# A change to a kernel

A Trainium2 kernel in raw Bass. Each change is traced through the code before it is run; then its result is given, and at the end why.

## The inputs

From the reference program:

~~~python
kernel_name = 'mk_adj_ffn_d1_adj_r2_e5c3f9'
_drawn_inputs = setup_inputs
def setup_inputs(seed: int=0):
    np.random.seed(seed)
    _w = jnp.asarray
    def _rec_inputs():
        import jax
        import jax.numpy as jnp
        _gk = jax.random.key(seed)
        x = -0.0002928 + 1 * jax.random.normal(jax.random.fold_in(_gk, 1), (2048, 512), jnp.float32)
        _w = (1.0 + jnp.arange(2048, dtype=jnp.float32)) ** (-0.5)
        _w = _w / _w.mean()
        _pij = jnp.clip(0.0078125 * _w[:, None] * _w[None, :], 0.0, 1.0)
        _a = jax.random.uniform(jax.random.fold_in(_gk, 2), (2048, 2048)) < _pij
        _af = _a.astype(jnp.float32)
        adj = _af
        return (x, adj)
    x, adj = _rec_inputs()
    def _L0_gnn_setup():
        import jax, jax.numpy as jnp
        import numpy as np
        N = 2048
        D_IN = 512
        H = 16
        DH = D_IN // H
        ALPHA = 0.2
        MASK_VAL = -65500.0
        key = jax.random.key(seed)
        ks = jax.random.split(key, 7)
        x = jax.random.normal(ks[0], (N, D_IN), dtype=jnp.float32)
        adj = jax.random.randint(ks[1], (N, N), 0, 2).astype(jnp.float32)
        s = 1.0 / np.sqrt(D_IN)
        W_seq = jax.random.normal(ks[2], (D_IN, D_IN), dtype=jnp.float32) * s
        a1 = jax.random.normal(ks[3], (DH,), dtype=jnp.float32) / np.sqrt(DH)
        a2 = jax.random.normal(ks[4], (DH,), dtype=jnp.float32) / np.sqrt(DH)
        W_out = jax.random.normal(ks[5], (D_IN, D_IN), dtype=jnp.float32) * s
        b_out = jax.random.normal(ks[6], (D_IN,), dtype=jnp.float32) * 0.01
        return {'x': x, 'adj': adj, 'W_seq': W_seq, 'a1': a1, 'a2': a2, 'W_out': W_out, 'b_out': b_out}
    _L0_gnn_all = _L0_gnn_setup()
    _L0_gnn_in = {k: v for k, v in _L0_gnn_all.items() if k in ('W_seq', 'a1', 'a2', 'W_out', 'b_out')}
    del _L0_gnn_all
    def _L0_ffn_setup():
        import jax, jax.numpy as jnp
        import numpy as np
        NUM_EXPERTS = 8
        CAPACITY_FACTOR = 1.0
        key = jax.random.key(seed)
        k1, k2, k3, k4 = jax.random.split(key, 4)
        B, S, D, E, F = (8, 1024, 512, NUM_EXPERTS, 2048)
        x = jax.random.normal(k1, (B, S, D), dtype=jnp.float32)
        router_w = jax.random.normal(k2, (D, E), dtype=jnp.float32) * D ** (-0.5)
        w1 = jax.random.normal(k3, (E, D, F), dtype=jnp.float32) * D ** (-0.5)
        w2 = jax.random.normal(k4, (E, F, D), dtype=jnp.float32) * F ** (-0.5)
        return {'x': x, 'router_w': router_w, 'w1': w1, 'w2': w2}
    _L0_ffn_all = _L0_ffn_setup()
    _L0_ffn_in = {k: v for k, v in _L0_ffn_all.items() if k in ('router_w', 'w1', 'w2')}
    del _L0_ffn_all
    return {'x': x, 'adj': adj, 'L0_gnn_W_seq': _L0_gnn_in['W_seq'], 'L0_gnn_a1': _L0_gnn_in['a1'], 'L0_gnn_a2': _L0_gnn_in['a2'], 'L0_gnn_W_out': _L0_gnn_in['W_out'], 'L0_gnn_b_out': _L0_gnn_in['b_out'], 'L0_ffn_router_w': _L0_ffn_in['router_w'], 'L0_ffn_w1': _L0_ffn_in['w1'], 'L0_ffn_w2': _L0_ffn_in['w2']}
def setup_inputs(seed=0):
    import zlib
    import numpy as np
    out = dict(_drawn_inputs(seed))
    spreads = {}
    factors = {'L0_gnn_b_out': 4.136}
    for name, (base, spread) in spreads.items():
        noise = np.random.default_rng([zlib.crc32(name.encode()), seed]).standard_normal(out[name].shape)
        drawn = base * np.exp(spread * noise) if base else spread * noise
        out[name] = jnp.asarray(drawn.astype(out[name].dtype))
    for name, factor in factors.items():
        out[name] = (out[name] * factor).astype(out[name].dtype)
    return out
~~~

## The kernel

This version passes the check below. Parts that the changes do not touch are left out, as marked.

~~~python
from contextlib import ExitStack
import concourse.bass as bass
from concourse import mybir
ALU = mybir.AluOpType
ACT = mybir.ActivationFunctionType
AX = mybir.AxisListType
F32 = mybir.dt.float32
BF16 = mybir.dt.bfloat16
F16 = mybir.dt.float16
I32 = mybir.dt.int32
U8 = mybir.dt.uint8
F8 = mybir.dt.float8e4
U32 = mybir.dt.uint32
F32R = mybir.dt.float32r
P = 128
EPS = 1e-5
ALPHA = 0.2
LO = 2048.0
SHIFT = 256.0
STEEP = 2.0 ** 100
EDGE = 112.0
OFF = 4096
DVE_TILES = (2, 5, 8, 11, 14)
def live(t, back, tiles):
    return not isinstance(t, int) or 0 <= t - back < tiles
def wait(eng, sem, count):
    if not isinstance(count, int) or count > 0:
        eng.wait_ge(sem, count)
class Steps:
    def __init__(self, eng, sem):
        self.eng, self.sem, self.base, self.n = eng, sem, 0, 0
    def done(self, ins):
        ins.then_inc(self.sem, 1)
        self.n += 1
        self.eng.wait_ge(self.sem, self.base + self.n)
def in_pairs(eng, tiles, first, last, body, steps=None, per=0, by=2):
    for t in range(first):
        body(t, t % by)
    loops = (tiles - first) // by
    if steps:
        start, steps.n, before = steps.base, 0, steps.n
        start = start + before
    with eng.Fori(0, loops) as i:
        for k in range(by):
            if steps:
                steps.base, steps.n = start + i * (by * per) + k * per, 0
            body(i * by + (first + k), k)
            assert not steps or steps.n == per, (steps.n, per)
    if steps:
        steps.base, steps.n = start + loops * by * per, 0
    for t in range(tiles, last):
        body(t, t % by)
def gnn_moe(nc, x, adj, W_seq, a1, a2, W_out, b_out, router_w, w1, w2, out):
    N, D = x.shape
    DH = a1.shape[0]
    H = D // DH
    E, _, F = w1.shape
    C = N // E
    T = N // P
    DK = D // P
    FT = F // P
    CT = C // P
    GP = FT // 2
    WC = 4
    FC = FT // WC
    DC = DH + 1
    VC = 2 * DC
    ROW = D + 4
    ACT_TILES = [j for j in range(T) if j not in DVE_TILES]
    ROW_LOADS = 4
    XB = 4
    NT, NM = 11, 8
    assert len(ACT_TILES) % NT == 0 and T % NM == 0
    s1T_dram = nc.dram_tensor("s1T_dram", (H, N), F32, kind="Internal").ap()
    slots_dram = nc.dram_tensor("slots_dram", (E * C, ROW), F32, kind="Internal").ap()
    with ExitStack() as ctx:
        def sem(name):
            return ctx.enter_context(nc.semaphore(name))
        CONST = 14336
        SIZE = 212608
        arena = ctx.enter_context(nc.sbuf_tensor("arena", [P, SIZE // 4], F32))
        cursor = [0]
        start_of = {}
        def at(offset, name, shape, dt):
            size = {F32: 4, F32R: 4, I32: 4, U32: 4, BF16: 2, F16: 2, U8: 1, F8: 1}[dt]
            n = size
            for s in shape[1:]:
                n *= s
            start_of[name] = offset
            cursor[0] = offset + (n + 31) // 32 * 32
            assert cursor[0] <= SIZE, (name, cursor[0])
            return nc.alloc_sbuf_tensor_at(name, shape, dt, offset=ARENA + offset)
        def after(name, shape, dt):
            return at(cursor[0], name, shape, dt)
        ARENA = 16512
        ident = at(0, "ident", [P, P], F32)
        ident_b = after("ident_b", [P, P], BF16)
        ones = after("ones", [H, P], F32)
        ones_b = after("ones_b", [P, P], BF16)
        earlier_b = after("earlier_b", [P, P], BF16)
        a_bc = after("a_bc", [P, 2, DH], F32)
        scores = after("scores", [P, T, 2 * H], F32)
        uu = after("uu", [P, H, T, 2], F32)
        uuV = after("uuV", [P, H, T, 2], F32)
        AA = after("AA", [P, H, T, 2], F32)
# ... lines 106 to 118 left out
        lonely = after("lonely", [P, 2], F32)
        router_sb = after("router_sb", [P, DK, E], F32)
        rden = after("rden", [P, 2, H], F32)
        logits = after("logits", [P, T, E], F32)
# ... lines 123 to 127 left out
        assert cursor[0] <= CONST, cursor[0]
        wout_sb = at(CONST, "wout_sb", [P, DK, D], F32)
        bout_bc = after("bout_bc", [P, D], F32)
        MAIN = cursor[0]
        adjT = at(MAIN, "adjT", [P, T, N], U8)
        above = [after(f"above{k}", [P, N], U8) for k in range(len(DVE_TILES))]
        relus = [after(f"relu{k}", [P, N], F8) for k in range(NT)]
# ... lines 135 to 137 left out
        both = after("both", [P, T, VC], F32)
        seq = after("seq", [P, T, D], F32)
        a_row = [after(f"a_row{k}", [P, N], F32) for k in range(2)]
        a_row_end = cursor[0]
        masks = [at(SIZE - (NM - k) * N, f"mask{k}", [P, N], U8) for k in range(NM)]
        assert a_row_end <= start_of["mask0"]
        adj_in = [at(start_of["hid"], "adj_in0", [P, N], F32), after("adj_in1", [P, N], F32)]
        adj_b = [after(f"adj_b{k}", [P, N], BF16) for k in range(2)]
        xn = [after(f"xn{k}", [P, D], F32) for k in range(2)]
        assert cursor[0] <= start_of["tables0"]
        slot_init = at(start_of["tables0"], "slot_init", [P, ROW], F32)
        w_times_a = after("w_times_a", [P, 4, DK, D // 2], F32)
        assert cursor[0] <= start_of["seq"]
        wseq_sb = at(start_of["a_row0"], "wseq_sb", [P, DK, D], F32)
        w_score = after("w_score", [P, DK, 2 * H], F32)
        assert cursor[0] <= start_of["mask0"]
        x_in = [at(start_of["mask0"] + k * D * 4, f"x_in{k}", [P, D], F32) for k in range(XB)]
        wseq_hi = at(start_of["above0"], "wseq_hi", [P, DK, D], F32R)
        wseq_lo = after("wseq_lo", [P, DK, D], F32R)
        xnT_hi = [after(f"xnT_hi{k}", [P, DK, P], F32R) for k in range(2)]
        xnT_lo = [after(f"xnT_lo{k}", [P, DK, P], F32R) for k in range(2)]
        w_score_hi = after("w_score_hi", [P, DK, 2 * H], F32R)
        w_score_lo = after("w_score_lo", [P, DK, 2 * H], F32R)
        assert cursor[0] <= start_of["hid"]
        s1T = at(start_of["mask0"], "s1T", [H, N], F32)
        assert cursor[0] + 6 * H * T * 4 <= SIZE
        sumB = [after(f"sumB{k}", [P, H, T], F32) for k in range(6)]
        rows = at(MAIN, "rows", [P, T, ROW], F32)
        heads = [after(f"heads{k}", [P, D], F32) for k in range(2)]
        headsT = [after(f"headsT{k}", [P, DK, P], F32) for k in range(2)]
        z = [after(f"z{k}", [P, D], F32) for k in range(2)]
        xn2 = [after(f"xn2_{k}", [P, D], F32) for k in range(2)]
        xn2T = [after(f"xn2T{k}", [P, DK, P], F32) for k in range(2)]
        assert cursor[0] <= start_of["hid"], (cursor[0], start_of["hid"])
        def parts(offset, name, shape):
            raw = at(offset, f"{name}_raw", shape, F32)
            lo = at(offset, f"{name}_lo", shape, F32R)
            return raw, after(f"{name}_hi", shape, F32R), lo
        W_BASE = SIZE - 2 * WC * 2 * FC * D * 4
        w2_raw, w2_hi, w2_lo = zip(*(parts(W_BASE + c * 2 * FC * D * 4, f"w2_{c}", [P, FC, D]) for c in range(WC)))
        w1_raw, w1_hi, w1_lo = zip(*(parts(W_BASE + (WC + c) * 2 * FC * D * 4, f"w1_{c}", [P, DK, F // WC]) for c in range(WC)))
        xT_hi = [at(CONST, "xT_hi0", [P, DK, C], F32R), after("xT_hi1", [P, DK, C], F32R)]
        xT_lo = [after(f"xT_lo{k}", [P, DK, C], F32R) for k in range(2)]
        h_raw, h_hi, h_lo = parts(cursor[0], "h", [P, FT, C])
        slot_rows = [after("slot_rows0", [P, ROW], F32)]
# ... lines 183 to 185 left out
        assert cursor[0] <= W_BASE, (cursor[0], W_BASE)
        ez = [at(start_of["scores"], "ez0", [P, D], F32), at(start_of["uu"], "ez1", [P, D], F32)]
        rt = [at(start_of["heads0"] + 512 * k, f"rt{k}", [P, T, E], F32) for k in range(8)]
        rt1 = [at(start_of["heads0"] + 4096 + 64 * k, f"rt1_{k}", [P, T], F32) for k in range(6)]
        cum_b = at(start_of["heads0"] + 4608, "cum_b", [P, T, E], BF16)
        oh_b = at(start_of["heads0"] + 4864, "oh_b", [P, T, E], BF16)
        ps = ctx.enter_context(nc.psum_tensor("ps", [P, 8, 512], F32))
        node_ps = ps[:, :, :].rearrange("p b (i c) -> p (b i) c", i=2)
        pool_step, dve_step = sem("pool_step"), sem("dve_step")
        consts = sem("consts")
        wseq_in, a_in, slot_init_out = sem("wseq_in"), sem("a_in"), sem("slot_init_out")
        x_loaded = [sem(f"x_loaded{k}") for k in range(XB)]
        adj_loaded = [sem(f"adj_loaded{k}") for k in range(2)]
        wa_products = sem("wa_products")
        xn_ready, deg_ready, adjb_ready = sem("xn_ready"), sem("deg_ready"), sem("adjb_ready")
        xn_turned, adj_turned0, adj_turned1 = sem("xn_turned"), sem("adj_turned0"), sem("adj_turned1")
        centered, xnT_hi_ready, scores_ready = sem("centered"), sem("xnT_hi_ready"), sem("scores_ready")
        wseq_hi_ready, wseq_ready, w_score_ready = sem("wseq_hi_ready"), sem("wseq_ready"), sem("w_score_ready")
        xnT_ready, adjT_half0, adjT_half1 = sem("xnT_ready"), sem("adjT_half0"), sem("adjT_half1")
        seq_product, seq_ready = sem("seq_product"), sem("seq_ready")
        s1_turned, s1T_ready, s1T_out = sem("s1_turned"), sem("s1T_ready"), sem("s1T_out")
        bmax_ready, bmax_turned = sem("bmax_ready"), sem("bmax_turned")
        bdiag_ready, bmax_spread = sem("bdiag_ready"), sem("bmax_spread")
        var_ready, dev_ready = sem("var_ready"), sem("dev_ready")
        args_ready, exps_ready, factors_ready = sem("args_ready"), sem("exps_ready"), sem("factors_ready")
        a_row_in = [sem(f"a_row_in{k}") for k in range(2)]
        relu_ready, above_ready = sem("relu_ready"), sem("above_ready")
        mask_ready, mask_used = sem("mask_ready"), sem("mask_used")
        value_ready, table_ready = sem("value_ready"), sem("table_ready")
# ... lines 215 to 233 left out
        def wait_apart(eng, sem, count):
            wait(eng, sem, count)
            if not isinstance(count, int):
                eng.sem_inc(waited, 1)
        def times_a(eng, i):
            half = slice(i // 2 * (D // 2), (i // 2 + 1) * (D // 2))
            for d in range(DK):
                ins = eng.tensor_tensor(w_times_a[:, i, d, :].rearrange("p (h c) -> p h c", c=DH),
                                        wseq_sb[:, d, half].rearrange("p (h c) -> p h c", c=DH),
                                        a_bc[:, i % 2, :].unsqueeze(1).broadcast_to([P, H // 2, DH]), ALU.mult)
            return ins
        block = ctx.enter_context(nc.Block())
        @block.sync
        def _(sp):
            sp.dma_start(wseq_sb[:], W_seq.rearrange("(k p) n -> p k n", p=P)).then_inc(wseq_in, 16)
            for i, a in enumerate((a1, a2)):
                sp.dma_start(a_bc[:, i, :], a.rearrange("(o d) -> o d", o=1).broadcast_to([P, DH])).then_inc(a_in, 16)
            sp.dma_start(router_sb[:], router_w.rearrange("(k p) e -> p k e", p=P)).then_inc(a_in, 16)
            def load(t, m):
                k = m % 2
                wait(sp, xn_ready, t - XB + 1)
                sp.dma_start(x_in[m][:], x[bass.ds(t * P, P), :]).then_inc(x_loaded[m], 16)
                wait(sp, deg_ready, t - 1)
                sp.dma_start(adj_in[k][:], adj[bass.ds(t * P, P), :]).then_inc(adj_loaded[k], 16)
            in_pairs(sp, T, XB, T, load, by=XB)
            sp.wait_ge(consts, 8)
# ... lines 260 to 264 left out
            sp.wait_ge(slot_init_out, 16)
            sp.wait_ge(seq_ready, T)
            def load_a(h, k):
                wait(sp, mask_ready, (h - 1) * T)
                sp.dma_start(a_row[k][:], s1T_dram[bass.ds(h, 1), :].broadcast_to([P, N])).then_inc(a_row_in[k], 16)
            in_pairs(sp, H, 2, H, load_a)
            sp.dma_start(wout_sb[:], W_out.rearrange("(k p) n -> p k n", p=P)).then_inc(post_in, 16)
# ... lines 272 to 278 left out
            def load_w1(e, c):
                sp.dma_start(w1_raw[c][:], w1[bass.ds(e, 1), :, c * (F // WC):(c + 1) * (F // WC)]
                             .rearrange("o (k p) f -> p (o k) f", p=P)).then_inc(w1_in[c], 16)
            def load_w2(e, c):
                sp.dma_start(w2_raw[c][:], w2[bass.ds(e, 1), c * FC * P:(c + 1) * FC * P, :]
                             .rearrange("o (k p) d -> p (o k) d", p=P)).then_inc(w2_in[c], 16)
# ... lines 285 to 287 left out
            def store(t, k):
                sp.wait_ge(row_ready, t + 1)
                sp.dma_start(out[bass.ds(t * P, P), :], rows[:, bass.ds(t, 1), 0:D].rearrange("p o d -> p (o d)")).then_inc(x1_out, 16)
            in_pairs(sp, T, 2, T, store)
            sp.wait_ge(heads_ready, T)
            for c in range(WC - 1):
                load_w2(0, c)
            def load_slots(e, k):
                for c in range(CT):
                    wait(sp, y_out[c], 16 * (e - 1))
                for c in range(CT):
                    sp.dma_start(slot_rows[CT * k + c][:], slots_dram[bass.ds(e * C + c * P, P), :]).then_inc(slot_in[k], 16)
            sp.wait_ge(scattered, 16 * T)
            load_slots(0, 0)
            load_slots(1, 1)
            def refill(e, k, more=True):
                for c in range(WC):
                    sp.wait_ge(h_product, (e - 1) * GP + (c + 1) * (GP // WC))
                    load_w1(e, c)
                for c in range(WC):
                    if c < WC - 1:
                        sp.wait_ge(w2_used, (e - 1) * (WC - 1) + c + 1)
                    else:
                        sp.wait_ge(y_product, e * CT)
                    load_w2(e, c)
                if more:
                    load_slots(e + 1, 1 - k)
# ... lines 315 to 322 left out
        def _(pool):
            pool.memset(ident[:], 0.0).then_inc(pool_step, 1)
            pool.memset(ones_b[:], 1.0).then_inc(consts, 1)
            pool.memset(ones[:], 1.0).then_inc(consts, 1)
            pool.memset(slot_init[:], 0.0).then_inc(pool_step, 1)
            pool.wait_ge(pool_step, 2)
            pool.affine_select(out=ident[:], in_=ident[:], compare_op=ALU.not_equal, fill=1.0, base=0,
                               pattern=[[-1, P]], channel_multiplier=1).then_inc(consts, 1)
            pool.memset(slot_init[:].bitcast(I32)[:, D + 1:D + 2], OFF).then_inc(consts, 1)
            pool.wait_ge(consts, 3)
            pool.tensor_copy(ident_b[:], ident[:]).then_inc(consts, 1)
            pool.affine_select(out=earlier_b[:], in_=ones_b[:], compare_op=ALU.is_gt, fill=0.0, base=0,
                               pattern=[[1, P]], channel_multiplier=-1).then_inc(consts, 1)
            pool.iota(first8_i[:], pattern=[[-1, E]], base=E, channel_multiplier=0).then_inc(consts, 1)
            pool.iota(rank8_i[:], pattern=[[C, E]], base=0, channel_multiplier=0).then_inc(consts, 1)
            pool.wait_ge(wseq_in, 16)
            pool.wait_ge(a_in, 48)
            for i in range(2, 4):
                times_a(pool, i).then_inc(wa_products, 1)
            pool.wait_ge(rows_in, 16 * ROW_LOADS)
            pool.iota(rows[:].bitcast(I32)[:, :, D + 1], pattern=[[P, T]], base=0, channel_multiplier=1).then_inc(token_number, 1)
            pool.wait_ge(token_number, 1)
            pool.wait_ge(slots_ready, 1)
            pool.wait_ge(row_ready, T)
            for t in range(T):
                pool.indirect_dma_start(slots_dram, bass.IndirectOffsetOnAxis(slot_i[:, t:t + 1], 0), rows[:, t, :], None,
                                        bounds_check=E * C - 1, oob_is_err=False).then_inc(scattered, 16)
            pool.wait_ge(x1_out, 16 * T)
            for e in range(E):
                for c in range(CT):
                    n = e * CT + c
                    pool.wait_ge(y_ready, n + 1)
                    pool.indirect_dma_start(out, bass.IndirectOffsetOnAxis(slot_rows[n % (2 * CT)][:].bitcast(U32)[:, D + 1:D + 2], 0),
                                            y[c][:], None, bounds_check=N - 1, oob_is_err=False).then_inc(y_out[c], 16)
            for c in range(CT):
                pool.wait_ge(y_out[c], 16 * E)
        @block.scalar
        def _(act):
            act.wait_ge(wseq_in, 16)
            act.activation(wseq_hi[:], wseq_sb[:], ACT.Copy).then_inc(wseq_hi_ready, 1)
            def prepare(t, m):
                k, q = m % 2, 1 - m % 2
                if live(t, 0, T):
                    wait(act, adj_turned1, t - 1)
                    act.wait_ge(adj_loaded[k], (t // 2 + 1) * 16 if isinstance(t, int) else (t - k) * 8 + 16)
                    act.activation(adj_b[k][:], adj_in[k][:], ACT.Copy, accum_out=deg[:, k:k + 1]).then_inc(deg_ready, 1)
                    act.wait_ge(centered, t + 1)
                    wait(act, xn_turned, t - 1)
                    act.activation(xn[k][:], x_in[m][:], ACT.Identity, bias=mean[:, k:k + 1]).then_inc(xn_ready, 1)
                if live(t, 1, T):
                    act.wait_ge(xn_turned, t)
                    wait(act, seq_product, t - 2)
                    act.activation(xnT_hi[q][:].rearrange("p a b -> p (a b)"), ps[:, q, :], ACT.Copy).then_inc(xnT_hi_ready, 1)
                    act.wait_ge(adj_turned0, t)
                    act.activation(adjT[:, 0:T // 2, bass.ds((t - 1) * P, P)],
                                   ps[:, 4, :].bitcast(BF16).rearrange("p (j i) -> p j i", i=P), ACT.Copy).then_inc(adjT_half0, 1)
                if live(t, 3, T):
                    act.wait_ge(seq_product, t - 2)
                    act.activation(seq[:, bass.ds(t - 3, 1), :].rearrange("p o d -> p (o d)"), ps[:, 2 + q, :], ACT.Copy).then_inc(seq_ready, 1)
            in_pairs(act, T, XB, T + 3, prepare, by=XB)
            act.wait_ge(var_ready, 1)
            act.activation(newton[1][:], newton[0][:], ACT.Sqrt).then_inc(dev_ready, 1)
            for g in range(4):
                act.wait_ge(s1_turned, g + 1)
                act.activation(s1T[:, g * 512:(g + 1) * 512], ps[0:H, g, :], ACT.Copy).then_inc(s1T_ready, 1)
            act.wait_ge(args_ready, 1)
            act.activation(sumB[2][:], sumB[0][:], ACT.Exp).then_inc(exps_ready, 1)
            act.activation(sumB[3][:], sumB[0][:], ACT.Exp, scale=ALPHA).then_inc(exps_ready, 1)
            act.wait_ge(args_ready, 3)
            act.activation(AA[:, :, :, 0], sumB[4][:], ACT.Exp, scale=1.0 - ALPHA).then_inc(exps_ready, 1)
            act.activation(AA[:, :, :, 1], sumB[5][:], ACT.Exp, scale=ALPHA - 1.0).then_inc(exps_ready, 1)
            def evacuate_low(h):
                wait(act, head_done, h)
                for half in range(2):
                    act.wait_ge(head_summed, h * 2 + half + 1)
                    s = slice(half * T // 2, (half + 1) * T // 2)
                    act.activation(both[:, s, :], node_ps[:, s, VC:2 * VC], ACT.Copy, scale=1.0 / LO).then_inc(lo_ready, 1)
            def head(h, k):
                for n, j in enumerate(ACT_TILES):
                    if n == 0:
                        act.wait_ge(a_row_in[k], (h // 2 + 1) * 16 if isinstance(h, int) else (h - k) * 8 + 16)
                        act.wait_ge(value_ready, h + 1)
                    wait_apart(act, mask_ready, (h if n >= NT else h - 1) * T + ACT_TILES[n - NT] + 1)
                    act.activation(relus[n % NT][:], a_row[k][:], ACT.Relu, scale=STEEP, bias=steep_now[:, k, j:j + 1],
                                   saturate=False).then_inc(relu_ready, 1)
                    if n == 3 and live(h, 1, H):
                        evacuate_low(h - 1)
            head(0, 0)
# ... lines 411 to 415 left out
            def post(t, k):
                q = 1 - k
                if live(t, 0, T):
                    act.wait_ge(heads_turned, t + 1)
                    wait(act, proj_product, t - 1)
                    act.activation(headsT[k][:].rearrange("p a b -> p (a b)"), ps[:, k, :], ACT.Copy).then_inc(headsT_ready, 1)
                if live(t, 5, T):
                    act.wait_ge(xn2_turned, t - 4)
                    wait(act, logit_product, t - 6)
                    act.activation(xn2T[q][:].rearrange("p a b -> p (a b)"), ps[:, 4 + q, :], ACT.Copy).then_inc(xn2T_ready, 1)
                if live(t, 3, T):
                    act.wait_ge(z_ready, t - 2)
                    wait(act, row_ready, t - 4)
                    act.activation(ez[q][:], z[q][:], ACT.Exp).then_inc(ez_ready, 1)
                if live(t, 4, T):
                    act.wait_ge(mean_ready, t - 3)
                    wait(act, xn2_turned, t - 5)
                    act.activation(xn2[k][:], ez[k][:], ACT.Identity, bias=mean[:, k:k + 1]).then_inc(xn2_ready, 1)
                    act.activation(rows[:, bass.ds(t - 4, 1), 0:D].rearrange("p o d -> p (o d)"), ez[k][:], ACT.Copy).then_inc(row_ready, 1)
            in_pairs(act, T, 8, T + 7, post)
            act.wait_ge(var_ready, 2)
# ... lines 437 to 439 left out
            def turn_slots(e, k):
                for c in range(CT):
                    act.wait_ge(sx_turned, e * CT + c + 1)
                    act.activation(xT_hi[k][:, :, c * P:(c + 1) * P],
                                   ps[:, 6 + c, :].rearrange("p (a b) -> p a b", b=P), ACT.Copy).then_inc(xT_hi_ready, 1)
            def first_part(hi, raw, loaded, e):
                act.wait_ge(loaded, e * 16 + 16)
                act.activation(hi[:], raw[:], ACT.Copy).then_inc(w_hi_ready, 1)
            def expert(e, k, more):
                for g in range(GP):
                    act.wait_ge(h_product, e * GP + g + 1)
                    for dst in (h_raw, h_hi):
                        ins = act.activation(dst[:, 2 * g:2 * g + 2, :].rearrange("p a b -> p (a b)"), ps[:, g % 4, :], ACT.Gelu_apprx_tanh)
                    ins.then_inc(h_hi_ready, 1)
                    if g % 2 == 0:
                        first_part(w2_hi[g // 2], w2_raw[g // 2], w2_in[g // 2], e)
                if more:
                    turn_slots(e + 1, 1 - k)
                    for c in range(WC):
                        first_part(w1_hi[c], w1_raw[c], w1_in[c], e + 1)
# ... lines 460 to 470 left out
        def _(dve):
            steps = Steps(dve, dve_step)
            def copy(dst, src):
                return dve.tensor_scalar(dst, src, 1.0, None, ALU.mult)
            def negative_mean(src, k, t, used, count, ready):
                st = stats[:, k, :]
                steps.done(dve.bn_stats(st, src))
                wait(dve, used, count)
                dve.tensor_scalar(mean[:, k:k + 1], st[:, 1:2], st[:, 4:5], -0.5, ALU.add, ALU.mult).then_inc(ready, 1)
                copy(tile_stats[:, bass.ds(t, 1), :].rearrange("p o c -> p (o c)"), st)
            def inverse_deviation(st, nth):
                a, b = newton[0], newton[1]
                steps.done(dve.tensor_tensor(a[:], st[:, :, 2], st[:, :, 5], ALU.add))
                steps.done(dve.tensor_scalar(a[:], a[:], 1.0 / D, EPS, ALU.mult, ALU.add))
                steps.done(dve.tensor_tensor(b[:], st[:, :, 1], st[:, :, 4], ALU.subtract))
                steps.done(dve.tensor_tensor(b[:], b[:], b[:], ALU.mult))
                dve.scalar_tensor_tensor(out=a[:], in0=b[:], scalar=0.25, in1=a[:], op0=ALU.mult, op1=ALU.add).then_inc(var_ready, 1)
                dve.wait_ge(dev_ready, nth)
                steps.done(dve.reciprocal(rstd[:], newton[1][:]))
                steps.done(dve.tensor_tensor(newton[1][:], rstd[:], rstd[:], ALU.mult))
                steps.done(dve.scalar_tensor_tensor(out=newton[1][:], in0=newton[1][:], scalar=-0.5, in1=newton[0][:], op0=ALU.mult, op1=ALU.mult))
                steps.done(dve.scalar_tensor_tensor(out=rstd[:], in0=newton[1][:], scalar=1.5, in1=rstd[:], op0=ALU.add, op1=ALU.mult))
            def sum_w_times_a(i):
                for d in range(DK):
                    ins = dve.tensor_reduce(w_score[:, d, (i % 2) * H + (i // 2) * (H // 2):(i % 2) * H + (i // 2 + 1) * (H // 2)],
                                            w_times_a[:, i, d, :].rearrange("p (h c) -> p h c", c=DH), AX.X, ALU.add)
                return ins
            dve.wait_ge(wseq_in, 16)
            dve.wait_ge(a_in, 48)
            for i in range(2):
                steps.done(times_a(dve, i))
                sum_w_times_a(i)
            def prepare(t, m):
                k, q = m % 2, 1 - m % 2
                if live(t, 3, T):
                    dve.wait_ge(seq_product, t - 2)
                    copy(scores[:, bass.ds(t - 3, 1), :].rearrange("p o d -> p (o d)"), ps[:, 6 + q, 0:2 * H]).then_inc(scores_ready, 1)
                if live(t, 0, T):
                    dve.wait_ge(x_loaded[m], (t // XB + 1) * 16 if isinstance(t, int) else (t - m) * (16 // XB) + 16)
                    negative_mean(x_in[m][:], k, t, xn_ready, t - 1, centered)
                    if isinstance(t, int) and t == 0:
                        dve.wait_ge(wseq_hi_ready, 1)
                        dve.tensor_tensor(wseq_lo[:], wseq_sb[:], wseq_hi[:].bitcast(F32), ALU.subtract).then_inc(wseq_ready, 1)
                    dve.wait_ge(deg_ready, t + 1)
                    steps.done(dve.tensor_scalar(lonely[:, k:k + 1], deg[:, k:k + 1], 0.0, None, ALU.is_equal))
                    dve.tensor_scalar(adj_b[k][:], adj_b[k][:], lonely[:, k:k + 1], EDGE, ALU.add, ALU.mult).then_inc(adjb_ready, 1)
                if live(t, 1, T):
                    dve.wait_ge(xnT_hi_ready, t)
                    wait(dve, seq_product, t - 2)
                    dve.tensor_tensor(xnT_lo[q][:].rearrange("p a b -> p (a b)"), ps[:, q, :],
                                      xnT_hi[q][:].rearrange("p a b -> p (a b)").bitcast(F32), ALU.subtract).then_inc(xnT_ready, 1)
                    dve.wait_ge(adj_turned1, t)
                    copy(adjT[:, T // 2:T, bass.ds((t - 1) * P, P)],
                         ps[:, 5, :].bitcast(BF16).rearrange("p (j i) -> p j i", i=P)).then_inc(adjT_half1, 1)
                if isinstance(t, int) and t == 1:
                    for i in range(2, 4):
                        dve.wait_ge(wa_products, i - 1)
                        ins = sum_w_times_a(i)
                    steps.done(ins)
                    steps.done(copy(w_score_hi[:], w_score[:]))
                    dve.tensor_tensor(w_score_lo[:], w_score[:], w_score_hi[:].bitcast(F32), ALU.subtract).then_inc(w_score_ready, 1)
            in_pairs(dve, T, XB, T + 3, prepare, steps, 2, by=XB)
            inverse_deviation(tile_stats, 1)
            dve.wait_ge(scores_ready, T)
            steps.done(dve.tensor_tensor(scores[:], scores[:], rstd[:].unsqueeze(2).broadcast_to([P, T, 2 * H]), ALU.mult))
            dve.tensor_reduce(bmax[:], scores[:, :, H:2 * H].rearrange("p t h -> p h t"), AX.X, ALU.max).then_inc(bmax_ready, 1)
            dve.wait_ge(bmax_turned, 1)
            steps.done(dve.tensor_reduce(bmaxT[:], ps[0:H, 4, 0:P], AX.X, ALU.max))
            dve.tensor_scalar(bdiag[:], ident[0:H, 0:H], bmaxT[:, 0:1], None, ALU.mult).then_inc(bdiag_ready, 1)
            dve.wait_ge(bmax_spread, 1)
            steps.done(dve.tensor_copy(B_bc[:], ps[:, 5, 0:H]))
            B_all = B_bc[:].unsqueeze(2).broadcast_to([P, H, T])
            s1 = scores[:, :, 0:H].rearrange("p t h -> p h t")
            s2 = scores[:, :, H:2 * H].rearrange("p t h -> p h t")
            dve.tensor_tensor(sumB[0][:], s2, B_all, ALU.subtract).then_inc(args_ready, 1)
            steps.done(dve.tensor_tensor(sumB[1][:], s1, B_all, ALU.add))
            dve.tensor_scalar(sumB[4][:], sumB[1][:], 0.0, None, ALU.min).then_inc(args_ready, 1)
            dve.tensor_scalar(sumB[5][:], sumB[1][:], 0.0, None, ALU.max).then_inc(args_ready, 1)
            dve.tensor_scalar(neg_b[:], s2, -1.0, None, ALU.mult)
            dve.tensor_scalar(steep_b[:], s2, STEEP, None, ALU.mult).then_inc(factors_ready, 1)
            dve.wait_ge(exps_ready, 2)
            dve.tensor_scalar(uu[:, :, :, 0], sumB[2][:], SHIFT * LO, None, ALU.mult)
            steps.done(dve.tensor_scalar(uu[:, :, :, 1], sumB[3][:], -SHIFT * LO, None, ALU.mult))
            steps.done(dve.tensor_tensor(uuV[:], uu[:], rstd[:].unsqueeze(1).unsqueeze(3).broadcast_to([P, H, T, 2]), ALU.mult))
            dve.wait_ge(seq_ready, T)
            def values(h, k):
                dve.tensor_scalar(steep_now[:, k, :], steep_b[:, bass.ds(h, 1), :].rearrange("p o t -> p (o t)"), 1.0, None, ALU.mult)
                v = value[:].rearrange("p t (b c) -> p t b c", b=2)
                u, uV = (a[:, bass.ds(h, 1), :, :].rearrange("p o t b -> p (o t) b") for a in (uu, uuV))
                dve.tensor_tensor(v[:, :, :, 0:DH], seq[:, :, bass.ds(h * DH, DH)].unsqueeze(2).broadcast_to([P, T, 2, DH]),
                                  uV.unsqueeze(3).broadcast_to([P, T, 2, DH]), ALU.mult)
                dve.tensor_copy(v[:, :, :, DH], u).then_inc(value_ready, 1)
            def split(h, k):
                dve.wait_ge(value_ready, h + 1)
                tb = tables[k]
                steps.done(dve.tensor_scalar(tb[:, :, 0:VC], value[:], 1.0 / LO, None, ALU.mult))
                steps.done(dve.scalar_tensor_tensor(out=tb[:, :, VC:2 * VC], in0=tb[:, :, 0:VC], scalar=-LO, in1=value[:],
                                                    op0=ALU.mult, op1=ALU.add))
                dve.tensor_scalar(tb[:, :, 2 * VC:3 * VC].rearrange("p t (b c) -> p t b c", b=2),
                                  tb[:, :, 0:2 * VC].rearrange("p t (b c) -> p t b c", b=2)[:, :, :, DC:VC],
                                  -1.0, None, ALU.mult).then_inc(table_ready, 1)
            def combine(h):
                for half in range(2):
                    s = slice(half * T // 2, (half + 1) * T // 2)
                    dve.wait_ge(lo_ready, h * 2 + half + 1)
                    ins = dve.tensor_tensor(both[:, s, :], node_ps[:, s, 0:VC], both[:, s, :], ALU.add).then_inc(sums_free, 1)
            def weigh(h):
                dve.wait_ge(sums_free, h * 2 + 4)
                b4 = both[:].rearrange("p t (b c) -> p t b c", b=2)
                A = AA[:, bass.ds(h, 1), :, :].rearrange("p o t b -> p (o t) b").unsqueeze(3).broadcast_to([P, T, 2, DC])
                steps.done(dve.tensor_tensor(b4, b4, A, ALU.mult))
                dve.tensor_tensor(hid[:, :, bass.ds(h, 1), :].rearrange("p t o c -> p t (o c)"), b4[:, :, 0, :], b4[:, :, 1, :],
                                  ALU.add).then_inc(head_done, 1)
            dve.sem_inc(sums_free, 2)
# ... lines 585 to 592 left out
            def head(h, k):
                def compare(d):
                    j = DVE_TILES[d]
                    dve.tensor_scalar(above[d][:], a_row[k][:], neg_b[:, bass.ds(h, 1), j:j + 1].rearrange("p o q -> p (o q)"),
                                      EDGE, ALU.is_gt, ALU.mult).then_inc(above_ready, 1)
                dve.wait_ge(a_row_in[k], (h // 2 + 1) * 16 if isinstance(h, int) else (h - k) * 8 + 16)
                compare(0)
                r = d = 0
                for j in range(T):
# ... lines 602 to 611 left out
                    dve.tensor_tensor(masks[j % NM][:].bitcast(I32), source[:].bitcast(I32), adjT[:, j, :].bitcast(I32),
                                      ALU.bitwise_and).then_inc(mask_ready, 1)
                    if j == 3 and live(h, 1, H):
                        combine(h - 1)
                    if j == 7 and live(h, 1, H):
# ... lines 617 to 638 left out
            def post(t, k):
                q = 1 - k
                if live(t, 7, T):
                    dve.wait_ge(logit_product, t - 6)
                    copy(logits[:, bass.ds(t - 7, 1), :].rearrange("p o e -> p (o e)"), ps[:, 6 + q, 0:E]).then_inc(logits_ready, 1)
                if live(t, 0, T):
                    hd = hid[:, bass.ds(t, 1), :, :].rearrange("p o h c -> p (o h) c")
# ... lines 646 to 672 left out
            top_all = top[:].unsqueeze(2).broadcast_to([P, T, E])
            dve.tensor_tensor(rt[0][:], logits[:], top_all, ALU.subtract).then_inc(top_gap, 1)
            dve.tensor_copy(first8[:], first8_i[:])
            dve.tensor_copy(rank8[:], rank8_i[:])
# ... lines 677 to 701 left out
            def norm_slots(e, k):
                dve.wait_ge(slot_in[k], (e // 2 + 1) * 16 * CT if isinstance(e, int) else (e - k) * 8 * CT + 16 * CT)
                for c in range(CT):
                    wait(dve, sx_turned, (e - 1) * CT + c + 1)
                    r = slot_rows[CT * k + c]
                    dve.tensor_scalar(slot_xn[c][:], r[:, 0:D], r[:, D + 2:D + 3], r[:, D + 3:D + 4], ALU.subtract, ALU.mult).then_inc(sx_ready, 1)
            def second_part(lo, raw, hi, count):
                dve.wait_ge(w_hi_ready, count)
                dve.tensor_tensor(lo[:], raw[:], hi[:].bitcast(F32), ALU.subtract).then_inc(w_ready, 1)
            def turn_slots(e, k):
                for c in range(CT):
                    s = slice(c * P, (c + 1) * P)
                    dve.wait_ge(xT_hi_ready, e * CT + c + 1)
                    dve.tensor_tensor(xT_lo[k][:, :, s], ps[:, 6 + c, :].rearrange("p (a b) -> p a b", b=P),
                                      xT_hi[k][:, :, s].bitcast(F32), ALU.subtract).then_inc(xT_ready, 1)
            def expert(e, k, more):
                for g in range(GP):
                    pair = slice(2 * g, 2 * g + 2)
                    dve.wait_ge(h_hi_ready, e * GP + g + 1)
                    dve.tensor_tensor(h_lo[:, pair, :], h_raw[:, pair, :], h_hi[:, pair, :].bitcast(F32), ALU.subtract).then_inc(h_ready, 1)
                    if g % 2 == 0:
                        second_part(w2_lo[g // 2], w2_raw[g // 2], w2_hi[g // 2], e * 2 * WC + WC + g // 2 + 1)
# ... lines 724 to 747 left out
        def _(pe):
            pe.wait_ge(consts, 8)
            pe.wait_ge(wseq_in, 16)
            def turn(dst_bank, src, ready):
                for d in range(DK):
                    ins = pe.transpose(ps[:, dst_bank, d * P:(d + 1) * P], src[:, d * P:(d + 1) * P], ident[:])
                ins.then_inc(ready, 1)
            def product(dst, a_hi, a_lo, b_hi, b_lo, first, last):
                for n, (a, b) in enumerate(((a_hi, b_hi), (a_hi, b_lo), (a_lo, b_hi))):
                    ins = pe.matmul(dst, a, b, start=first and n == 0, stop=last and n == 2, skip_group_check=True)
                return ins
            def prepare(t, k):
                q = 1 - k
                if live(t, 1, T):
                    pe.wait_ge(xn_ready, t)
                    wait(pe, xnT_ready, t - 2)
                    turn(q, xn[q], xn_turned)
                    pe.wait_ge(adjb_ready, t)
                    for half, (left, turned) in enumerate(((adjT_half0, adj_turned0), (adjT_half1, adj_turned1))):
                        wait(pe, left, t - 1)
                        bank = ps[:, 4 + half, :].bitcast(BF16)
                        for j in range(T // 2):
                            jt = half * (T // 2) + j
                            ins = pe.transpose(bank[:, j * P:(j + 1) * P], adj_b[q][:, jt * P:(jt + 1) * P], ident_b[:])
                        ins.then_inc(turned, 1)
                if live(t, 2, T):
                    if isinstance(t, int) and t == 2:
                        pe.wait_ge(wseq_ready, 1)
                    pe.wait_ge(xnT_ready, t - 1)
                    wait(pe, seq_ready, t - 3)
                    for d in range(DK):
                        product(ps[:, 2 + k, :], xnT_hi[k][:, d, :], xnT_lo[k][:, d, :], wseq_hi[:, d, :], wseq_lo[:, d, :], d == 0, d == DK - 1)
                    if isinstance(t, int) and t == 2:
                        pe.wait_ge(w_score_ready, 1)
                    wait(pe, scores_ready, t - 3)
                    for d in range(DK):
                        ins = product(ps[:, 6 + k, 0:2 * H], xnT_hi[k][:, d, :], xnT_lo[k][:, d, :], w_score_hi[:, d, :], w_score_lo[:, d, :],
                                      d == 0, d == DK - 1)
                    ins.then_inc(seq_product, 1)
            in_pairs(pe, T, 4, T + 3, prepare)
            pe.wait_ge(seq_ready, T)
            pe.wait_ge(scores_ready, T)
            pe.wait_ge(adjT_half0, T)
            pe.wait_ge(adjT_half1, T)
            pe.wait_ge(bmax_ready, 1)
            pe.transpose(ps[0:H, 4, 0:P], bmax[:], ident[:]).then_inc(bmax_turned, 1)
            for g in range(4):
                for t in range(4 * g, 4 * g + 4):
                    ins = pe.transpose(ps[0:H, g, (t % 4) * P:(t % 4 + 1) * P], scores[:, t, 0:H], ident[:])
                ins.then_inc(s1_turned, 1)
                if g == 0:
                    pe.wait_ge(bdiag_ready, 1)
                    pe.matmul(ps[:, 5, 0:H], ones[:], bdiag[:], start=True, stop=True).then_inc(bmax_spread, 1)
            pe.wait_ge(s1T_ready, 4)
# ... lines 802 to 825 left out
            def post(t, k):
                q = 1 - k
                if live(t, 2, T):
                    pe.wait_ge(headsT_ready, t - 1)
                    wait(pe, z_ready, t - 3)
                    for d in range(DK):
                        ins = pe.matmul(ps[:, 2 + k, :], headsT[k][:, d, :], wout_sb[:, d, :], start=(d == 0), stop=(d == DK - 1))
                    ins.then_inc(proj_product, 1)
                if live(t, 6, T):
                    pe.wait_ge(xn2T_ready, t - 5)
                    wait(pe, logits_ready, t - 7)
                    for d in range(DK):
                        ins = pe.matmul(ps[:, 6 + k, 0:E], xn2T[k][:, d, :], router_sb[:, d, :], start=(d == 0), stop=(d == DK - 1))
                    ins.then_inc(logit_product, 1)
                if live(t, 0, T):
                    pe.wait_ge(heads_ready, t + 1)
                    wait(pe, headsT_ready, t - 1)
                    turn(k, heads[k], heads_turned)
                if live(t, 5, T):
                    pe.wait_ge(xn2_ready, t - 4)
                    wait(pe, xn2T_ready, t - 6)
# ... lines 847 to 852 left out
            def turn_slots(e):
                for c in range(CT):
                    pe.wait_ge(sx_ready, e * CT + c + 1)
                    wait(pe, xT_ready, (e - 1) * CT + c + 1)
                    turn(6 + c, slot_xn[c], sx_turned)
# ... lines 858 to 897 left out
_INS = ["x", "adj", "L0_gnn_W_seq", "L0_gnn_a1", "L0_gnn_a2", "L0_gnn_W_out", "L0_gnn_b_out",
        "L0_ffn_router_w", "L0_ffn_w1", "L0_ffn_w2"]
def kernel(**inputs):
# ... lines 901 to 906 left out
    for name in _INS:
        a = _np.ascontiguousarray(inputs[name])
        arrays[f"in_{name}_dram"] = a
        args.append(nc.dram_tensor(f"in_{name}_dram", a.shape, _mybir.dt.from_np(a.dtype), kind="ExternalInput").ap())
    out = nc.dram_tensor("out_0_dram", inputs["x"].shape, _mybir.dt.float32, kind="ExternalOutput").ap()
# ... lines 912 to 915 left out
~~~

## The check

Each version is built for the chip and then run in the instruction-level simulator with its race detector on. The run must end, and the outputs must be finite and agree with the reference within bounds. A version can fail by a data race, a semaphore race, a deadlock, NaN or inf, wrong values, a read of memory that it has not written, or a refusal by the build. The simulator fills memory that was never written with NaN and refuses most reads of bytes that still belong to an earlier tile.

## Change 1, to the kernel above

~~~diff
--- before.py
+++ after.py
@@ -152,12 +152,11 @@
         w_score = after("w_score", [P, DK, 2 * H], F32)
         assert cursor[0] <= start_of["mask0"]
         x_in = [at(start_of["mask0"] + k * D * 4, f"x_in{k}", [P, D], F32) for k in range(XB)]
-        wseq_hi = at(start_of["above0"], "wseq_hi", [P, DK, D], F32R)
-        wseq_lo = after("wseq_lo", [P, DK, D], F32R)
+        HC = D // 2
+        wcat_hi = at(start_of["above0"], "wcat_hi", [P, DK, 2, HC + H], F32R)
+        wcat_lo = after("wcat_lo", [P, DK, 2, HC + H], F32R)
         xnT_hi = [after(f"xnT_hi{k}", [P, DK, P], F32R) for k in range(2)]
         xnT_lo = [after(f"xnT_lo{k}", [P, DK, P], F32R) for k in range(2)]
-        w_score_hi = after("w_score_hi", [P, DK, 2 * H], F32R)
-        w_score_lo = after("w_score_lo", [P, DK, 2 * H], F32R)
         assert cursor[0] <= start_of["hid"]
         s1T = at(start_of["mask0"], "s1T", [H, N], F32)
         assert cursor[0] + 6 * H * T * 4 <= SIZE
@@ -359,7 +358,7 @@
         @block.scalar
         def _(act):
             act.wait_ge(wseq_in, 16)
-            act.activation(wseq_hi[:], wseq_sb[:], ACT.Copy).then_inc(wseq_hi_ready, 1)
+            act.activation(wcat_hi[:, :, :, 0:HC], wseq_sb[:].rearrange("p k (g c) -> p k g c", c=HC), ACT.Copy).then_inc(wseq_hi_ready, 1)
             def prepare(t, m):
                 k, q = m % 2, 1 - m % 2
                 if live(t, 0, T):
@@ -378,7 +377,7 @@
                                    ps[:, 4, :].bitcast(BF16).rearrange("p (j i) -> p j i", i=P), ACT.Copy).then_inc(adjT_half0, 1)
                 if live(t, 3, T):
                     act.wait_ge(seq_product, t - 2)
-                    act.activation(seq[:, bass.ds(t - 3, 1), :].rearrange("p o d -> p (o d)"), ps[:, 2 + q, :], ACT.Copy).then_inc(seq_ready, 1)
+                    act.activation(seq[:, bass.ds(t - 3, 1), :].rearrange("p o (g c) -> p (o g) c", g=2), ps[:, 2 + 4 * q:4 + 4 * q, 0:HC], ACT.Copy).then_inc(seq_ready, 1)
             in_pairs(act, T, XB, T + 3, prepare, by=XB)
             act.wait_ge(var_ready, 1)
             act.activation(newton[1][:], newton[0][:], ACT.Sqrt).then_inc(dev_ready, 1)
@@ -504,13 +503,14 @@
                 k, q = m % 2, 1 - m % 2
                 if live(t, 3, T):
                     dve.wait_ge(seq_product, t - 2)
-                    copy(scores[:, bass.ds(t - 3, 1), :].rearrange("p o d -> p (o d)"), ps[:, 6 + q, 0:2 * H]).then_inc(scores_ready, 1)
+                    copy(scores[:, bass.ds(t - 3, 1), :].rearrange("p o (g h) -> p (o g) h", g=2), ps[:, 2 + 4 * q:4 + 4 * q, HC:HC + H]).then_inc(scores_ready, 1)
                 if live(t, 0, T):
                     dve.wait_ge(x_loaded[m], (t // XB + 1) * 16 if isinstance(t, int) else (t - m) * (16 // XB) + 16)
                     negative_mean(x_in[m][:], k, t, xn_ready, t - 1, centered)
                     if isinstance(t, int) and t == 0:
                         dve.wait_ge(wseq_hi_ready, 1)
-                        dve.tensor_tensor(wseq_lo[:], wseq_sb[:], wseq_hi[:].bitcast(F32), ALU.subtract).then_inc(wseq_ready, 1)
+                        dve.tensor_tensor(wcat_lo[:, :, :, 0:HC], wseq_sb[:].rearrange("p k (g c) -> p k g c", c=HC),
+                                          wcat_hi[:, :, :, 0:HC].bitcast(F32), ALU.subtract).then_inc(wseq_ready, 1)
                     dve.wait_ge(deg_ready, t + 1)
                     steps.done(dve.tensor_scalar(lonely[:, k:k + 1], deg[:, k:k + 1], 0.0, None, ALU.is_equal))
                     dve.tensor_scalar(adj_b[k][:], adj_b[k][:], lonely[:, k:k + 1], EDGE, ALU.add, ALU.mult).then_inc(adjb_ready, 1)
@@ -527,8 +527,9 @@
                         dve.wait_ge(wa_products, i - 1)
                         ins = sum_w_times_a(i)
                     steps.done(ins)
-                    steps.done(copy(w_score_hi[:], w_score[:]))
-                    dve.tensor_tensor(w_score_lo[:], w_score[:], w_score_hi[:].bitcast(F32), ALU.subtract).then_inc(w_score_ready, 1)
+                    ws = w_score[:].rearrange("p k (g h) -> p k g h", g=2)
+                    steps.done(copy(wcat_hi[:, :, :, HC:HC + H], ws))
+                    dve.tensor_tensor(wcat_lo[:, :, :, HC:HC + H], ws, wcat_hi[:, :, :, HC:HC + H].bitcast(F32), ALU.subtract).then_inc(w_score_ready, 1)
             in_pairs(dve, T, XB, T + 3, prepare, steps, 2, by=XB)
             inverse_deviation(tile_stats, 1)
             dve.wait_ge(scores_ready, T)
@@ -775,14 +776,13 @@
                         pe.wait_ge(wseq_ready, 1)
                     pe.wait_ge(xnT_ready, t - 1)
                     wait(pe, seq_ready, t - 3)
-                    for d in range(DK):
-                        product(ps[:, 2 + k, :], xnT_hi[k][:, d, :], xnT_lo[k][:, d, :], wseq_hi[:, d, :], wseq_lo[:, d, :], d == 0, d == DK - 1)
+                    wait(pe, scores_ready, t - 3)
                     if isinstance(t, int) and t == 2:
                         pe.wait_ge(w_score_ready, 1)
-                    wait(pe, scores_ready, t - 3)
-                    for d in range(DK):
-                        ins = product(ps[:, 6 + k, 0:2 * H], xnT_hi[k][:, d, :], xnT_lo[k][:, d, :], w_score_hi[:, d, :], w_score_lo[:, d, :],
-                                      d == 0, d == DK - 1)
+                    for g in range(2):
+                        for d in range(DK):
+                            ins = product(ps[:, 2 + 4 * k + g, 0:HC + H], xnT_hi[k][:, d, :], xnT_lo[k][:, d, :],
+                                          wcat_hi[:, d, g, :], wcat_lo[:, d, g, :], d == 0, d == DK - 1)
                     ins.then_inc(seq_product, 1)
             in_pairs(pe, T, 4, T + 3, prepare)
             pe.wait_ge(seq_ready, T)
~~~

### Trace

1. The hunks, in order.
   - Allocation: `wseq_hi/lo` and `w_score_hi/lo` become `wcat_hi/lo`, shape [P, 4, 2, 272] F32R. `HC` is 256 and `H` is 16.
   - ACT: the hi part goes to columns 0:256 of each group.
   - ACT: the `seq` copy reads banks 2+4q and 3+4q, columns 0:256.
   - DVE: the `scores` copy reads the same two banks, columns 256:272.
   - DVE: the lo part goes to `wcat_lo` columns 0:256.
   - DVE at t == 1: the score weights go to columns 256:272 of both buffers.
   - PE: two groups g write banks 2+4k+g, 272 columns each. The `scores_ready` and `w_score_ready` waits move ahead of all the products.

2. Space. The old total was 2 × 8192 for the weights plus 2 × 512 for the scores, 17408 bytes. The new total is 2 × 4·2·272·4 = 2 × 8704 = 17408. The end against `start_of["hid"]` is unchanged. `xnT_hi0` moves from 16384 to 17408 after `above0`, and 8704 is a multiple of 32. The later overlays `above` and `relus` cover the moved bytes. ACT waits for `seq_product` up to 16 before its relus, and DVE passes `dve.wait_ge(seq_ready, T)` before its compares. PE has therefore stopped reading these bytes by then.

3. Do the columns mean the same? `w_score` holds (i % 2)·16 + (i // 2)·8, so columns 0:16 are s1 and 16:32 are s2. Under "(g h)" with g=2, group 0 is s1 and group 1 is s2. `scores` is split the same way, and `seq` is split into columns 0:256 and 256:512, as is `wseq_sb`. Every value returns to its former place.

4. Who writes `wcat` before PE reads it? Columns 0:256 of hi come from ACT, and of lo from DVE after `dve.wait_ge(wseq_hi_ready, 1)`, ending in `wseq_ready`. Columns 256:272 of hi are followed by `steps.done`, then lo with `w_score_ready`. At t == 2 PE waits for both names before its first product. Nothing unwritten is read, and all four writes give F32R outputs. The DVE step count at t == 1 keeps its two extra `done` calls, and that trip is in the unrolled part (first = 4).

5. Could the earlier `w_score_ready` wait deadlock? PE step 2 first turns tile 1 and then waits. DVE step 1 needs `xnT_hi_ready` 1, `adj_turned1` 1 and `wa_products` 1 and 2. The turns come from PE step 1, and the products come from Pool after `wseq_in` and `a_in`. None of them needs a `seq_product`, so the wait is met. For a middle trip, t = 6: PE waits for `scores_ready` 3, which DVE gives in its step 5 after `seq_product` 3, from PE step 4. The chain runs forwards.

6. Operand rules. 272 fp32 columns are 1088 bytes, inside one 2 KiB bank. Each g has its own bank, so `start` at d == 0 clears only that bank's bits. The two groups run one after the other and in different banks, so neither loses its sum. The bank slice reaches 8 at most (q = 1: 6:8). The 4-D views have k and g steps of 544 and 272, which join evenly, so no operand needs more dimensions than before.

7. PE against the readers. At t = 6, k = 0, PE writes banks 2 and 3, last used for tile 2 at step 4. It first holds `seq_ready` ≥ 3 and `scores_ready` ≥ 3, so both readers of tile 2 have finished. Meanwhile the readers of tile 3 use q = 1, banks 6 and 7. At t = 7 the sets swap under counts of 4. At the last product, t = 17, k = 1, the counts are 14. Adjacency transposes use banks 4 and 5, and the x turns use 0 and 1. No PE write meets a reader.

8. After the loop PE waits for `seq_ready` T and `scores_ready` T before writing banks 0 to 5. Those bank reuses remain ordered.

9. Now the two readers against each other. At t = 6, q = 1, ACT does `act.wait_ge(seq_product, t - 2)` and reads `ps[:, 2 + 4 * q:4 + 4 * q, 0:HC]`, banks 6 and 7. DVE does `dve.wait_ge(seq_product, t - 2)` and reads the same slice's columns `HC:HC + H`. Both are released by count 4. Is either ordered after the other by another line? The `scores` copy comes first in DVE's step. In ACT's step the `seq` copy comes last, after `centered` ≥ 7 at t = 6, and DVE increments `centered` in `negative_mean`, issued after the `scores` copy.

10. That line has to be tested. `centered` 7 comes from the DVE `tensor_scalar` that follows the `scores` copy and a `steps.done(dve.bn_stats(...))`, whose wait holds DVE until `bn_stats` completes. DVE is strict FIFO. For t = 3 to 15, then, the PSUM reads of the copy should have ended before ACT passes `centered`. In the machine's terms this separates them, although no semaphore of the copy itself (`scores_ready`) is waited on by ACT.

11. The tail steps lack that cover. For t = 16, 17 and 18, `live(t, 0, T)` is false, so ACT has no `centered` wait. At t = 16, q = 1, ACT has `xn_turned` 16, `adj_turned0` 16 and then `seq_product` 14. At t = 17 and 18 `live(t, 1, T)` is false too. ACT then does only `seq_product` 15 and later 16, and DVE does the same. At t = 18, q = 1, both engines leave their waits on the same increment and read banks 6 and 7. ACT takes 2 × 256 columns and DVE takes 2 × 16. Nothing orders them.

12. Is that a fault when both only read, in disjoint columns? The Trainium skill's page "PSUM — Partial Sum Buffer" says that two different engines on one bank and quadrant at once raise `PSUM_COLLISION`, with a ScalarE read against a VectorE read included, even on disjoint columns. Before the change the readers used banks 2+q and 6+q. Elsewhere the printed code keeps them apart: `xnT_lo` waits for `xnT_hi_ready`, and `combine` waits for `lo_ready`. The overlap at t = 17 and 18 is new.

13. Weighing. Space, column layout, weight readiness, PE reuse and waits all close. The remaining fault is the unordered ACT and DVE reading of banks 2/3 and 6/7 in the tail, most plainly at t = 17 and 18 on the shared `seq_product` wait. The forecast is a PSUM bank conflict. The doubt is whether the race check counts a pair of reads; if it does not, nothing else stops the version.

Verdict before the run: it fails with a data race (chance of passing: 42 in 100).

### Result

The version failed with a data race.

~~~text
PsumBankConflict: PSUM bank conflict (core 0): Activation READ(ps) and the earlier DVE READ(ps) both use PSUM bank 6, partitions 0-31, and nothing orders them: the earlier instruction is DVE instruction #151 and engine Activation is only synchronized with DVE instructions through #148.
Prior Instruction I-1973 : DVE TensorScalarPtr wait:S[seq_product]>=14 out=[dt.float32@scores_55_set+416:[[512, 128], [1, 32]]] in=[dt.float32@ps_set+3328:[[4096, 128], [512, 2], [1, 16]], 1] op0=AluOpType.mult reverse0=False op1=AluOpType.bypass reverse1=False apply_transpose=False is_tensor_scalar_addr=False is_scalar_tensor_tensor=False is_tensor_tensor_scan=False negate_second_output=False  update:S[scores_ready]++1
Current Instruction I-969 : ACT Activation wait:S[seq_product]>=14 out=[dt.float32@seq_106_set+6656:[[8192, 128], [1, 512]]] in=[dt.float32@ps_set+3072:[[4096, 128], [512, 2], [1, 256]], 0, 1, 0] func=ActivationFunctionType.Copy  update:S[seq_ready]++1
~~~

## Trying a fix

Step 11 found this: count 14 in both waits is t = 16, q = 1, bank 6. ACT is synchronized only through DVE #148, while the `scores` copy is #151. ACT must wait for that copy, and `scores_ready`, which it already increments, supplies the missing edge.

~~~diff
--- before.py
+++ after.py
@@ -378,4 +378,5 @@
                 if live(t, 3, T):
                     act.wait_ge(seq_product, t - 2)
+                    act.wait_ge(scores_ready, t - 2)
                     act.activation(seq[:, bass.ds(t - 3, 1), :].rearrange("p o (g c) -> p (o g) c", g=2), ps[:, 2 + 4 * q:4 + 4 * q, 0:HC], ACT.Copy).then_inc(seq_ready, 1)
             in_pairs(act, T, XB, T + 3, prepare, by=XB)
~~~

At step t, count t - 2 covers the `scores` copy of tile t - 3, so the `seq` copy follows it in every trip, tail included. The reverse order already runs through `seq_ready`, PE and `seq_product`. The new wait should not deadlock: DVE copies first in its step, and its previous step needs nothing later from ACT. Counts end at 16 and no space changes. A hidden fault in the new layout remains possible. Chance of passing: 91 in 100.

The patched version passed the check.

The passing run confirms that the wait on `scores_ready` orders ACT's read after DVE's in the simulator; the patched version was not run on a chip. It cures the fault and keeps the packed layout. It gives up only the overlap of the two reads on their shared banks, which had to go. The tail trips alone needed it. The reverse wait, DVE's copy on `seq_ready`, would deadlock at t = 3 to 15, where ACT waits for that step's `centered`.

## Why change 1 failed

The deciding rule is the check's: two engines on one PSUM bank and partitions must be ordered, two reads included. The Trainium skill's page "PSUM — Partial Sum Buffer" says the same of the hardware. Before the change the two readers used separate banks, 2 + q and 6 + q, so a shared `seq_product` wait did no harm.

A run on a chip may be spoiled: that page reports `PSUM_COLLISION` and mostly wrong data for ScalarE and VectorE reads that overlap, even in disjoint columns. Not run.

The trace in hindsight. The forecast was right. Steps 9 to 12 decided it: the shared slice, the cover of `centered` for t = 3 to 15, its loss in the tail, and the rule that reads collide too. The last clause of step 6 is false: the reads of `ps` by ACT and DVE go from two dimensions to three, as the message prints for the new form, and so do the writes of columns 0:256 of `wcat_hi` and `wcat_lo`. That did no harm.

Step 11 lists t = 16 with its remaining waits, and the check met the fault there, while the trace stresses t = 17 and 18 as the plainest cases. The absence of a report before t = 16 agrees with step 10. The doubt in step 13, whether a pair of reads counts, is settled: it does.

To carry over. When a change packs two results into one PSUM bank, check that accesses by different engines to the same 32-partition quadrant of it, reads included, are ordered on every trip, especially in tail trips where a condition drops the wait that ordered them by accident.
